# A change to a kernel

A Trainium2 kernel in raw Bass. Each change is traced through the code before it is run; then its result is given, and at the end why.

## The inputs

From the reference program:

~~~python
kernel_name = 'mk_audio_tower_d1_tok_audfeat768_r4_3a4d3a'
~~~

The reference program's inputs, by name, type and shape:

~~~text
x: float32 [8, 750, 192]
L0_tok_w_dw: float32 [192, 1, 7]
L0_tok_b_dw: float32 [192]
L0_tok_w_pw: float32 [192, 192, 1]
L0_tok_b_pw: float32 [192]
L0_tok_gamma: float32 [192]
L0_tok_beta: float32 [192]
L0_attn_w_qkv: float32 [192, 768]
L0_attn_temp: float32 [12, 1]
L0_attn_w_out: float32 [768, 192]
L0_attn_b_out: float32 [192]
L0_ffn_g1: float32 [192]
L0_ffn_b1: float32 [192]
L0_ffn_g2: float32 [192]
L0_ffn_b2: float32 [192]
L0_ffn_Wr: float32 [192]
L0_ffn_br: float32 []
L0_ffn_Wq: float32 [192, 192]
L0_ffn_bq: float32 [192]
L0_ffn_Wk: float32 [192, 192]
L0_ffn_bk: float32 [192]
L0_ffn_Wv: float32 [192, 192]
L0_ffn_bv: float32 [192]
L0_ffn_Wo: float32 [192, 192]
L0_ffn_bo: float32 [192]
L0_ffn_Wm: float32 [192, 192]
L0_ffn_bm: float32 [192]
L0_ffn_W1: float32 [192, 768]
L0_ffn_bf1: float32 [768]
L0_ffn_W2: float32 [768, 192]
L0_ffn_bf2: float32 [192]
~~~

## The kernel

This version passes the check below. Parts that the changes do not touch are left out, as marked.

~~~python
import concourse.bass as bass
from concourse import mybir
from contextlib import ExitStack
B, S, D, K = 8, 750, 192, 7
N = S // 2
P, T = 125, 3
C, CT = 96, 2
H1, IT = 12, 6
KF = N // 2 + 1
KL = D // 2 + 1
DV = D + 2
NE = N + 1
SEL = int(round(0.15 * N))
Q = 64
EPS = 1e-5
class Signal:
    def __init__(self, sem, per_batch):
        self.sem, self.per_batch = sem, per_batch
    def of(self, b, j=None):
        return self.sem, b * self.per_batch + (self.per_batch if j is None else j)
    def before(self, b, j=None):
        j = self.per_batch if j is None else j
        return self.sem, b * self.per_batch + (j - self.per_batch)
def audio_tower(nc, dram, out):
    fp32, bf16, fp32r = mybir.dt.float32, mybir.dt.bfloat16, mybir.dt.float32r
    ALU, ACT, AX = mybir.AluOpType, mybir.ActivationFunctionType, mybir.AxisListType
    with ExitStack() as ctx:
        def sb(name, shape, dt=fp32):
            return ctx.enter_context(nc.sbuf_tensor(name, shape, dt))
        def signal(name, per_batch=1):
            return Signal(ctx.enter_context(nc.semaphore(name)), per_batch)
# ... lines 32 to 38 left out
        w_qkv = sb("w_qkv_sb", [C, 2, CT, IT * 128], fp32r)
# ... lines 40 to 44 left out
        w_k = sb("w_k_sb", [C, 2, CT, D], fp32r)
        b_k = sb("b_k_sb", [C, CT])
        w_v = sb("w_v_sb", [C + 1, 2, CT, DV], fp32r)
        w_q = sb("w_q_sb", [C + 1, CT, D])
        w_o = sb("w_o_sb", [C + 1, CT, D])
        w_m = sb("w_m_sb", [C + 1, CT, D])
        w_mp = sb("w_mp", [C + 1, 2, CT, D], fp32r)
# ... lines 52 to 57 left out
        w_1 = sb("w_1_sb", [C, 2, CT, IT * 128], fp32r)
# ... lines 59 to 66 left out
        n2T = sb("n2T", [C, 2, CT, NE], fp32r)
# ... lines 68 to 70 left out
        scratch = sb("scratch", [128, 2, CT * NE])
        fc = scratch[0:C, 0].rearrange("c (t n) -> c t n", n=NE)
        fs = scratch[0:C, 1].rearrange("c (t n) -> c t n", n=NE)
        sines = even[:, :, 0:KL]
        xh = even
        xhT = sb("xhT", [C, 2, CT, NE], fp32r)
# ... lines 77 to 80 left out
        w_s = sb("w_s", [128, IT, NE])
        w_sq = sb("w_sq", [128, IT, NE])
# ... lines 83 to 85 left out
        lg = sb("lg", [128, NE])
        lgm = sb("lgm", [128, 4])
        pi = sb("pi", [128, NE])
        pi_high = sb("pi_high", [128, NE], fp32r)
        pi_parts = sb("pi_parts", [128, NE], fp32r)
        u = w_sq
        junk = sb("junk", [128, 2, NE])
# ... lines 93 to 98 left out
        nT = sb("nT", [C + 1, 2, CT, NE], fp32r)
        kT = sb("kT", [C, CT, NE])
        v = sb("v", [P, T, D])
        sexp = sb("sexp", [P, T])
        less = sb("less", [P, T, NE], bf16)
        putT = sb("putT", [Q, NE])
# ... lines 105 to 115 left out
        probs = sb("probs", [128, IT, NE])
        head_sel32 = probs[:, :, 0:128]
        w_k32 = kT[:].rearrange("c t n -> c (t n)")[:, 0:CT * D].rearrange("c (t d) -> c t d", d=D)
        w_v32 = v[0:C + 1].rearrange("c t n -> c (t n)")[:, 0:CT * (D + 1)].rearrange("c (t d) -> c t d", d=D + 1)
        probsT = sb("probsT", [P, IT, T, 128])
        spreader = sb("spreader", [128, IT, 32])
        cx0 = sb("cx0", [C, CT, Q])
        cx1 = sb("cx1", [C, CT, Q])
# ... lines 124 to 129 stand in the diff
        gelu = sb("gelu", [128, IT, NE])
        res_f = sb("res_f", [P, T, D])
        y_out = res_f
        xb = ctx.enter_context(nc.psum_tensor("xb", [128, 2, 512], fp32))
        yb = ctx.enter_context(nc.psum_tensor("yb", [128, 2, 512], fp32))
        zb = ctx.enter_context(nc.psum_tensor("zb", [128, 4, 512], fp32))
        taps_in = signal("taps_in", 16)
        first_in = signal("first_in", 16)
        x_ready = signal("x_ready", 16)
        dft_in = signal("dft_in", 16)
        norm_in = signal("norm_in", 16)
        qkv_in = signal("qkv_in", 16)
        head_in = signal("head_in", 16)
# ... lines 143 to 149 stand in the diff
        fa_ready, fcs_done = signal("fa_ready"), signal("fcs_done")
        y_ready, sines_done, spec_done = signal("y_ready", 2), signal("sines_done"), signal("spec_done")
        bn1, ag1, ve1, rs1 = signal("bn1"), signal("ag1"), signal("ve1"), signal("rs1")
        lnt_done, h0_done = signal("lnt_done", T), signal("h0_done", T)
        bn2, ag2, ve2, rs2 = signal("bn2"), signal("ag2"), signal("ve2"), signal("rs2")
        xh_done, xhT_ready, xhT_high, xhT_done = signal("xh_done", T), signal("xhT_ready"), signal("xhT_high", CT), signal("xhT_done", CT)
        qkv_ready, sq_done = signal("qkv_ready", IT), signal("sq_done", IT)
# ... lines 157 to 189 left out
        w1_ready, gelu_done = signal("w1_ready", IT), signal("gelu_done", IT)
        w2_ready, y_done, stored = signal("w2_ready", 2), signal("y_done", 2), signal("stored", 16)
# ... lines 192 to 196 left out
        def pieces(dst, name, cols=slice(None)):
            dst = dst if isinstance(dst, bass.AP) else dst[:]
            n = dst.shape[0]
            cut = n - n % 16
            src = dram[name]
            return [(dst[r0:r1, cols], src[r0:r1, cols]) for r0, r1 in ((0, cut), (cut, n)) if r1 > r0]
        firsts = pieces(w_pw, "w_pw") + pieces(dw[C:C + 1, 0, :], "ones_row")
        dfts = pieces(dft_n, "dft_n") + pieces(dft_d, "dft_d")
        norms = pieces(ident, "ident") + pieces(rows, "rows", slice(0, 2))
        qkvs = pieces(w_qkv32, "w_qkv")
        heads = (pieces(head_mask, "head_mask") + pieces(temp, "temp") + pieces(head_sel32, "head_sel") + pieces(low_rows, "low_rows")
                 + pieces(rows, "rows", slice(2, 8)))
        rests = [x for dst, name in (
# ... lines 210 to 219 stand in the diff
            step(2, 1, 0, 3)
            with eng.Fori(3, B - 1) as i:
                step(i, i - 1, i - 2, i + 1)
            step(B - 1, B - 2, B - 3, None)
            step(None, B - 1, B - 2, None)
            step(None, None, B - 1, None)
        def frames(t):
            return xb[0:P, t] if t < 2 else zb[0:P, 3]
        def score_bank(j):
# ... lines 229 to 234 stand in the diff
            sp.dma_start(x_in[:], dram["x"][0]).then_inc(x_ready.sem, 16)
            for dst, src in firsts:
                sp.dma_start(dst, src).then_inc(first_in.sem, 16)
            for dst, src in dfts:
                sp.dma_start(dst, src).then_inc(dft_in.sem, 16)
            for dst, src in norms:
                sp.dma_start(dst, src).then_inc(norm_in.sem, 16)
            for dst, src in qkvs:
                sp.dma_start(dst, src).then_inc(qkv_in.sem, 16)
            for dst, src in heads:
                sp.dma_start(dst, src).then_inc(head_in.sem, 16)
            def load(b):
                sp.wait_ge(*dw_done.before(b))
                sp.dma_start(x_in[:], dram["x"][b]).then_inc(x_ready.sem, 16)
# ... lines 249 to 255 stand in the diff
                if not first(b):
                    done, ring = (v if isinstance(v, int) else sp.snap(v) for v in (done, ring))
                    sp.wait_ge(stored.sem, ring)
                sp.wait_ge(y_done.sem, done)
                sp.wait_ge(first_in.sem, FIRST)
                sp.dma_start(out[b].rearrange("(t p) d -> p t d", p=P), y_out[:]).then_inc(stored.sem, 16)
            load(2)
            load(3)
            load(4)
            store(0)
            with sp.Fori(3, B - 2) as i:
# ... lines 267 to 275 stand in the diff
            dve.memset(ones_bf[:], 1.0).then_inc(consts.sem, 1)
            dve.memset(nr[:, :, D + 1:D + 2], 1.0).then_inc(consts.sem, 1)
            dve.memset(w_s[:, :, N:NE], 1.0).then_inc(consts.sem, 1)
            dve.wait_ge(taps_in.sem, 16)
            def stats(src, buffers, bn):
                for t in range(T):
                    ins = dve.bn_stats(buffers[0][:, t, :], src[:, t, :])
# ... lines 283 to 292 left out
            def depthwise(b, k0, k1):
                if b is None:
# ... lines 295 to 299 left out
                for k in range(k0, k1):
                    for c in range(CT):
                        src = x_in[:, c, k:k + S]
                        if k == 0:
                            ins = dve.tensor_scalar(dw[0:C, c, :], src, w_dw[:, c, 0:1], w_dw[:, c, K:K + 1], ALU.mult, ALU.add)
                        else:
                            dve.wait_ge(*dw_done.of(b, CT * (k - 1) + c + 1))
                            ins = dve.scalar_tensor_tensor(out=dw[0:C, c, :], in0=src, scalar=w_dw[:, c, k:k + 1],
                                                           in1=dw[0:C, c, :], op0=ALU.mult, op1=ALU.add)
                        ins.then_inc(dw_done.sem, 1)
            def depthwise_first():
                dve.wait_ge(*x_ready.of(0))
                for t in range(T):
# ... lines 313 to 315 left out
                    for k in range(K):
                        for c in range(CT):
                            src, dst = x_in[:, c, k + f0:k + f1], dw[0:C, c, f0:f1]
                            if k == 0:
                                ins = dve.tensor_scalar(dst, src, w_dw[:, c, 0:1], w_dw[:, c, K:K + 1], ALU.mult, ALU.add)
                            else:
                                dve.wait_ge(sem, base + CT * (k - 1) + c + 1)
# ... lines 323 to 328 stand in the diff
                for t in range(T):
                    dve.wait_ge(*relu_done.of(b, t + 1))
                    src = frames(t)
                    dve.scalar_tensor_tensor(out=pooled_h[:, t, :], in0=src[:, D:2 * D], scalar=0.0, in1=even[:, t, :],
                                             op0=ALU.max, op1=ALU.max).then_inc(pool_done.sem, 1)
            def spectrum_stats(b):
                if first(b):
# ... lines 336 to 342 left out
                dve.tensor_tensor(res[:, :, KL:D], cosines[:, :, KL - 2:0:-1], sines[:, :, KL - 2:0:-1], ALU.subtract)\
# ... lines 344 to 346 left out
            def spectrum_center(b):
                aggregate(b, ln1, bn1, ag1)
                plus_eps(ln1, ve1)
                for t in range(T):
                    dve.scalar_tensor_tensor(out=res[:, t, :], in0=res[:, t, :], scalar=ln1[1][:, t, 0:1], in1=rows[:, 0, :],
                                             op0=ALU.subtract, op1=ALU.mult).then_inc(lnt_done.sem, 1)
# ... lines 353 to 362 left out
            def second_norm(b):
# ... lines 364 to 366 left out
                for t in range(T):
                    dve.tensor_scalar(xh[:, t, :], res[:, t, :], ln2[1][:, t, 0:1], ln2[3][:, t:t + 1],
                                      ALU.subtract, ALU.mult).then_inc(xh_done.sem, 1)
            def front_input(b):
                for c in range(CT):
                    dve.wait_ge(*xhT_high.of(b, c + 1))
                    dve.tensor_tensor(xhT[:, 1, c, 0:N], xb[0:C, c, 0:N], xhT[:, 0, c, 0:N], ALU.subtract).then_inc(xhT_done.sem, 1)
# ... lines 374 to 384 left out
            def token_max(b):
                dve.wait_ge(*lg_ready.of(b))
                dve.tensor_reduce(lgm[:, 0:1], xb[:, 0, 0:N], AX.X, ALU.max, negate=True).then_inc(lmax_done.sem, 1)
            def token_softmax(b):
# ... lines 389 to 392 left out
                dve.tensor_scalar(pi[:, 0:N], lg[:, 0:N], lgm[:, 2:3], None, ALU.mult).then_inc(pi_steps.sem, 1)
                dve.wait_ge(*pi_steps.of(b, 2))
                dve.reciprocal(pi[:, N:NE], lgm[:, 3:4]).then_inc(pi_steps.sem, 1)
# ... lines 396 to 402 left out
            def token_products(b, j0, j1):
                for j in range(j0, j1):
                    dve.wait_ge(*pib_ready.of(b, j + 1))
                    dve.tensor_tensor(u[:, j, :], w_s[:, j, :], xb[:, j % 2, 0:NE], ALU.mult).then_inc(u_done.sem, 1)
# ... lines 407 to 410 left out
            def dots_of(b, j):
                dve.wait_ge(*u_done.of(b, j + 1))
                dve.tensor_tensor_reduce(out=junk[:, j % 2, 0:N], in0=u[:, j, 0:N], in1=w_s[:, j, 0:N], scale=1.0, scalar=0.0,
                                         op0=ALU.mult, op1=ALU.add, accum_out=dots[:, j:j + 1]).then_inc(dots_done.sem, 1)
            def scaled_weights(b):
                if first(b):
                    dve.wait_ge(rest_in.sem, REST)
                dve.wait_ge(*dots_done.of(b))
                dve.tensor_tensor(natt[:], dots[:], u[:, :, N], ALU.mult).then_inc(att_steps.sem, 1)
# ... lines 420 to 426 left out
            def third_norm(b):
                dve.wait_ge(*hb_done.of(b))
                for k, (t0, t1) in enumerate(((0, 2), (2, 3))):
                    dve.wait_ge(*o_ready.of(b, k + 1))
                    dve.tensor_tensor(res[:, t0:t1, :], xb[0:P, k, 0:D * (t1 - t0)].rearrange("p (t d) -> p t d", d=D),
                                      res[:, t0:t1, :], ALU.add).then_inc(h1_done.sem, 1)
# ... lines 433 to 440 left out
                for t in range(T):
                    dve.scalar_tensor_tensor(out=nr[:, t, 0:D], in0=res[:, t, :], scalar=ln3[1][:, t, 0:1], in1=rows[:, 3, :],
                                             op0=ALU.subtract, op1=ALU.mult).then_inc(nrt_done.sem, 1)
# ... lines 444 to 449 left out
            def block_input(b):
                if not first(b):
                    dve.wait_ge(*h2_done.before(b))
                for t in range(T):
                    dve.tensor_scalar(zed[:, t, :], res[:, t, :], ln3[1][:, t, 0:1], rs34[:, 0, t:t + 1],
                                      ALU.subtract, ALU.mult).then_inc(z_done.sem, 1)
            def pooled_row(b):
                dve.wait_ge(*pwm_high.of(b))
                dve.tensor_tensor(w_mp[C:C + 1, 1, 1, :], w_m[C:C + 1, 1, :], w_mp[C:C + 1, 0, 1, :], ALU.subtract)\
                   .then_inc(pwm_low.sem, 1)
            def routed_input(b):
                dve.wait_ge(*nT_high.of(b))
                dve.tensor_tensor(nT[0:C, 1, :, 0:N], zb[0:C, 0:2, 0:N], nT[0:C, 0, :, 0:N], ALU.subtract).then_inc(nT_done.sem, 1)
            def score_row(b):
                dve.wait_ge(*sc_row_high.of(b))
                dve.tensor_tensor(nT[C:C + 1, 1, 1, 0:N], zb[C:C + 1, 2, 0:N], nT[C:C + 1, 0, 1, 0:N], ALU.subtract)\
# ... lines 466 to 471 left out
            def ranks(b):
# ... lines 473 to 478 left out
                for t in range(T):
                    if t > 0:
                        dve.tensor_scalar(less[:, t, 0:P * t], zb[0:P, 2, 0:P * t], nr[:, t, D:D + 1], None, ALU.is_gt)
                    if t < T - 1:
                        dve.tensor_scalar(less[:, t, P * t + P:N], zb[0:P, 2, P * t + P:N], nr[:, t, D:D + 1], None, ALU.is_ge)
# ... lines 484 to 500 left out
            def slots(b):
# ... lines 502 to 504 left out
                dve.tensor_scalar(putT[:, 0:N], zb[0:Q, 3, 0:N], slot[:], None, ALU.is_equal).then_inc(putT_done.sem, 1)
# ... lines 506 to 513 left out
            def attention_max(b, j):
# ... lines 515 to 517 left out
                dve.tensor_reduce(nmax[:, j:j + 1], score_bank(j)[:, 0:N], AX.X, ALU.max, negate=True).then_inc(qmax_done.sem, 1)
# ... lines 519 to 537 left out
            def attention_out(b):
# ... lines 539 to 542 left out
                dve.tensor_tensor(att[:], zb[0:Q, 1, 0:D], msel[:], ALU.subtract).then_inc(att_done.sem, 1)
            def fifth_norm(b):
# ... lines 545 to 547 left out
                for k, (t0, t1) in enumerate(((0, 2), (2, 3))):
                    dve.wait_ge(*mix_ready.of(b, k + 1))
                    dve.tensor_tensor(h2[:, t0:t1, :], zb[0:P, 2 + k, 0:D * (t1 - t0)].rearrange("p (t d) -> p t d", d=D),
                                      zed[:, t0:t1, :], ALU.add).then_inc(h2_done.sem, 1)
# ... lines 552 to 557 left out
                for t in range(T):
                    dve.scalar_tensor_tensor(out=n2[:, t, :], in0=h2[:, t, :], scalar=ln5[1][:, t, 0:1], in1=rows[:, 5, :],
                                             op0=ALU.subtract, op1=ALU.mult).then_inc(n2t_done.sem, 1)
# ... lines 561 to 564 left out
                    dve.scalar_tensor_tensor(out=n2[:, t, :], in0=n2[:, t, :], scalar=ln5[3][:, t:t + 1], in1=rows[:, 6, :],
                                             op0=ALU.mult, op1=ALU.add).then_inc(n2_done.sem, 1)
            def forward_input(b):
                dve.wait_ge(*n2T_high.of(b))
                dve.tensor_tensor(n2T[:, 1, :, 0:N], zb[0:C, 0:2, 0:N], n2T[:, 0, :, 0:N], ALU.subtract).then_inc(n2T_done.sem, 1)
            def result(b, i):
                if i == 0:
# ... lines 572 to 584 stand in the diff
                depthwise(w, *taps[0])
                if middle:
                    scores(q)
                    ranks(q)
                if front:
                    spectrum_stats(p)
                if middle:
                    slots(q)
                    pooled_tokens(q)
                if front:
# ... lines 595 to 597 left out
                if front:
                    spectrum_norm(p)
                if middle:
                    score_row(q)
                if front:
                    second_norm(p)
                if middle:
# ... lines 605 to 610 stand in the diff
                    if middle:
                        attention_max(q, j)
                    if j in (1, 3, 5):
                        depthwise(w, *taps[1 + j // 2])
                if front:
                    token_norms(p)
                    if first(p):
                        dve.tensor_copy(head_sel[:], head_sel32).then_inc(consts.sem, 1)
                depthwise(w, *taps[4])
                if front:
# ... lines 621 to 623 left out
                if front:
# ... lines 625 to 628 left out
                if front:
                    token_products(p, 3, 5)
                if middle:
                    attention_out(q)
                if front:
                    token_products(p, 5, 6)
                    scaled_weights(p)
                if middle:
                    fifth_norm(q)
# ... lines 638 to 649 stand in the diff
            pipeline(dve, step)
# ... lines 651 to 670 stand in the diff
            def step(p, q, r, w):
                if p is not None:
                    power(p, ln1[3], ln1[2], ve1, rs1)
                if p is not None:
                    power(p, ln2[3], ln2[2], ve2, rs2)
                if p is not None:
                    if first(p):
# ... lines 678 to 690 stand in the diff
                    power(p, rs34, ve34, ve3, rs3)
                if q is not None:
                    pool.wait_ge(*h2_done.of(q))
                    pool.wait_ge(*hz_done.of(q))
                    if not first(q):
                        pool.wait_ge(*stored.before(q))
                    pool.tensor_tensor(res_f[:], res_q[:], h2[:], ALU.add).then_inc(h12_done.sem, 1)
                if p is not None:
# ... lines 699 to 702 left out
            pipeline(pool, step)
        @block.scalar
        def _(act):
            def relu(b):
                if not first(b):
                    act.wait_ge(*xhT_ready.before(b))
                for t in range(T):
# ... lines 710 to 715 stand in the diff
                    act.wait_ge(*o_ready.before(b))
                act.activation(fc[:, :, 0:KF], xb[0:C, :, 0:KF], ACT.Copy)
                act.activation(fs[:, :, 0:KF], xb[0:C, :, KF:2 * KF], ACT.Copy)
                act.activation(fc[:, :, KF:N], xb[0:C, :, KF - 1:0:-1], ACT.Copy)
                act.activation(fs[:, :, KF:N], xb[0:C, :, 2 * KF - 1:KF:-1], ACT.Copy, scale=-1.0).then_inc(fcs_done.sem, 1)
            def spectrum_sines(b):
                act.wait_ge(*y_ready.of(b, 1))
                act.activation(sines, xb[0:P, 1, 0:T * KL].rearrange("p (t l) -> p t l", l=KL), ACT.Copy).then_inc(sines_done.sem, 1)
# ... lines 724 to 730 stand in the diff
                    act.activation(xhT[:, 0, c, 0:N], xb[0:C, c, 0:N], ACT.Copy).then_inc(xhT_high.sem, 1)
                if first(b):
                    act.wait_ge(consts.sem, FILLS)
            def squares(b, j):
                act.wait_ge(*qkv_ready.of(b, j + 1))
                if j == 0 and not first(b):
                    act.wait_ge(*dots_done.before(b))
                    act.wait_ge(*o_ready.before(b))
                act.activation(w_s[:, j, 0:N], xb[:, j % 2, 0:N], ACT.Copy)
                act.activation(w_sq[:, j, 0:N], xb[:, j % 2, 0:N], ACT.Square, accum_out=nrm[:, j:j + 1]).then_inc(sq_done.sem, 1)
            def token_exp(b):
                act.wait_ge(*lmax_done.of(b))
                act.activation(lg[:, 0:N], xb[:, 0, 0:N], ACT.Exp, bias=lgm[:, 0:1], accum_out=lgm[:, 1:2]).then_inc(lexp_done.sem, 1)
            def scaled_weights(b):
                if first(b):
                    act.wait_ge(rest_in.sem, REST)
                act.wait_ge(*att_steps.of(b))
                for j in range(3):
                    ins = act.activation(w_oa[:, j, :], w_out[:, j, :], ACT.Copy, scale=natt[:, j:j + 1])
                ins.then_inc(woa_act_done.sem, 1)
            def routed_input(b):
                act.wait_ge(*nT_ready.of(b))
# ... lines 753 to 759 stand in the diff
                if not first(b):
                    act.wait_ge(*ql_ready.before(b))
                for c in range(CT):
                    ins = act.activation(kT[:, c, 0:N], zb[0:C, 2 + c, 0:N], ACT.Identity, bias=b_k[:, c:c + 1])
                ins.then_inc(kT_done.sem, 1)
                for k, (t0, t1) in enumerate(((0, 2), (2, 3))):
                    src = zb[0:P, k, 0:DV * (t1 - t0)].rearrange("p (t d) -> p t d", d=DV)
# ... lines 767 to 769 left out
                    act.activation(sexp[:, t0:t1], src[:, :, D], ACT.Exp, scale=-1.0).then_inc(sexp_done.sem, 1)
                for k, (t0, t1) in enumerate(((0, 2), (2, 3))):
                    src = zb[0:P, k, 0:DV * (t1 - t0)].rearrange("p (t d) -> p t d", d=DV)
                    act.activation(v[:, t0:t1, :], src[:, :, 0:D], ACT.Copy).then_inc(v_done.sem, 1)
            def score_row(b):
                act.wait_ge(*less_done.of(b))
                act.activation(nT[C:C + 1, 0, 1, 0:N], zb[C:C + 1, 2, 0:N], ACT.Copy).then_inc(sc_row_high.sem, 1)
            def pooled_row(b):
# ... lines 778 to 780 left out
                act.activation(w_m[C:C + 1, 1, :], zb[0:1, 1, 64:64 + D], ACT.Copy).then_inc(pwm_done.sem, 1)
                act.wait_ge(*pwm_done.of(b))
                act.activation(w_mp[C:C + 1, 0, 1, :], w_m[C:C + 1, 1, :], ACT.Copy).then_inc(pwm_high.sem, 1)
            def slots(b):
                act.wait_ge(*put_ready.of(b))
                act.activation(put[:], zb[0:P, 0, 0:T * Q].rearrange("p (t q) -> p t q", q=Q), ACT.Copy).then_inc(put_done.sem, 1)
            def selected(b):
                act.wait_ge(*ns_ready.of(b))
                act.activation(nsT[0:C, 0, :], zb[0:C, 3, 0:Q], ACT.Copy)
                act.activation(nsT[:, 1, :], zb[0:C + 1, 3, Q:2 * Q], ACT.Copy).then_inc(ns_done.sem, 1)
            def selected_mix(b):
                act.wait_ge(*ms_ready.of(b))
                if not first(b):
                    act.wait_ge(*att_done.before(b))
                act.activation(msel[:], zb[0:Q, 1, 0:D], ACT.Copy).then_inc(ms_done.sem, 1)
# ... lines 796 to 802 stand in the diff
                act.activation(probs[:, j, 0:N], score_bank(j)[:, 0:N], ACT.Exp, bias=nmax[:, j:j + 1],
                               accum_out=psum_p[:, j:j + 1]).then_inc(prob_done.sem, 1)
            def turned(b, j):
                act.wait_ge(*prT_ready.of(b, j + 1))
                act.activation(probsT[:, j, :, :], zb[0:P, 2 + j % 2, 0:T * 128].rearrange("p (t q) -> p t q", q=128),
                               ACT.Copy).then_inc(prT_done.sem, 1)
            def context(b):
                act.wait_ge(*pv_ready.of(b))
                if not first(b):
                    act.wait_ge(*cx1_done.before(b))
                even_rows = zb[0:C, 0, 0:4 * Q].rearrange("c (k a q) -> c k a q", k=CT, a=2)[:, :, 0, :]
                act.activation(cx0[:], even_rows, ACT.Copy, scale=parity[:, 0:1]).then_inc(cx0_done.sem, 1)
# ... lines 815 to 821 stand in the diff
            def gelus(b, j):
                act.wait_ge(*w1_ready.of(b, j + 1))
                if j == 0 and not first(b):
                    act.wait_ge(*w2_ready.before(b))
                act.activation(gelu[:, j, 0:N], yb[:, j % 2, 0:N], ACT.Gelu, bias=b_1[:, j:j + 1]).then_inc(gelu_done.sem, 1)
            def step(p, q, r, w):
# ... lines 828 to 833 stand in the diff
                    spectrum_parts(p)
                if middle:
                    keys_values(q)
                if last and middle:
# ... lines 838 to 843 stand in the diff
                    gelus(r, 0)
                    gelus(r, 1)
                    gelus(r, 2)
                if middle:
                    slots(q)
                if last:
                    gelus(r, 3)
# ... lines 851 to 853 left out
                if last:
# ... lines 855 to 858 left out
                if front:
                    front_input(p)
                if last and middle:
                    act.activation(table_hint[:], ones[0:1, 0:1], ACT.Exp)
                for j in range(IT):
                    if middle:
                        exponentials(q, j)
                    if front:
# ... lines 867 to 872 left out
                if front:
# ... lines 874 to 876 left out
                if front:
# ... lines 878 to 882 left out
        def _(pe):
            mm = pe.matmul
            def transposes(src, dst):
                for c in range(CT):
                    for t in range(T):
                        ins = pe.transpose(dst[0:C, c, tok(t)], src[:, t, chan(c)], ident[0:P, 0:P])
# ... lines 889 to 894 left out
            def pointwise(b, q):
# ... lines 896 to 898 left out
                for t in range(T):
# ... lines 900 to 904 left out
                    if t == 2 and q is not None and not first(q):
# ... lines 906 to 926 left out
                            ins = mm(xb[0:P, r, KL * t:KL * t + KL], f[:, c, tok(t)], dft_d[:, r, c, :], start=(c == 0), stop=(c == 1))
                    ins.then_inc(y_ready.sem, 1)
            def front_input(b):
                if first(b):
                    pe.wait_ge(norm_in.sem, NORM)
                pe.wait_ge(*xh_done.of(b))
                transposes(xh, xb).then_inc(xhT_ready.sem, 1)
# ... lines 934 to 940 stand in the diff
                    if j == 0:
                        pe.wait_ge(*xhT_done.of(b, c + 1))
                    ins = split_product(xb[:, j % 2, 0:NE], w_qkv[:, :, c, 128 * j:128 * j + 128], xhT[:, :, c, :], c == 0, c == 1)
                ins.then_inc(qkv_ready.sem, 1)
            def token_logits(b):
                pe.wait_ge(*rhead_done.of(b))
                for j in range(IT):
                    g = j % 4
                    ins = mm(xb[32 * g:32 * g + 32, 0, 0:N], rhead[:, j, :], w_sq[:, j, 0:N], start=(j < 4), stop=(j + 4 >= IT))
                ins.then_inc(lg_ready.sem, 1)
            def spread(b, j):
                if j == 0:
                    if first(b):
                        pe.wait_ge(consts.sem, SELECTORS)
# ... lines 955 to 957 left out
                mm(xb[:, j % 2, 0:NE], head_sel[:, j, :], pi_parts[:], start=True, stop=True).then_inc(pib_ready.sem, 1)
# ... lines 959 to 965 left out
                    if t:
                        ins.then_inc(o_ready.sem, 1)
            def routed_input(b):
                pe.wait_ge(*nr_done.of(b))
                if not first(b):
                    pe.wait_ge(*n2T_done.before(b))
# ... lines 972 to 978 stand in the diff
                if not first(b):
                    pe.wait_ge(*h2_done.before(b))
                for k in range(CT):
                    for c in range(CT):
                        ins = split_product(zb[0:C, 2 + k, 0:NE], w_k[:, :, c, chan(k)], nT[0:C, :, c, :], c == 0, c == 1)
                ins.then_inc(k_ready.sem, 1)
                for t in range(T):
                    o = zb[0:P, t // 2, DV * (t % 2):DV * (t % 2) + DV]
                    split_product(o, nT[:, :, 0, tok(t)], w_v[:, :, 0, :], True, False)
                    ins = split_product(o, nT[0:C, :, 1, tok(t)], w_v[0:C, :, 1, :], False, True)
# ... lines 989 to 1006 left out
            def pooled_row(b):
                pe.wait_ge(*pl_done.of(b))
                for c in range(CT):
                    ins = mm(zb[0:1, 1, 64:64 + D], pl[:, c:c + 1], w_m[0:C, c, :], start=(c == 0), stop=(c == 1))
                ins.then_inc(pwm_ready.sem, 1)
            def ranks(b):
                pe.wait_ge(*less_done.of(b))
                for t in range(T):
                    ins = mm(zb[0:Q, 3, 0:N], ones_bf[:], less[:, t, 0:N], start=(t == 0), stop=(t == T - 1))
# ... lines 1016 to 1028 left out
            def selected_products(b):
# ... lines 1030 to 1036 left out
                for c in range(CT):
                    ins = mm(zb[0:Q, 1, 0:D], nsT[:, c, :], w_m[:, c, :], start=(c == 0), stop=(c == 1))
                ins.then_inc(ms_ready.sem, 1)
            def logits(b, c, r):
# ... lines 1041 to 1045 left out
                if r is not None:
                    pe.wait_ge(*gelu_done.of(r, IT - 1 + c))
                for i in range(3):
                    rows32 = slice(32 * i, 32 * i + 32)
                    ins = mm(score_bank(3 * c + i)[:, 0:N], qb[rows32, c, :, :].rearrange("p h q -> p (h q)"), kT[rows32, c, 0:N],
# ... lines 1051 to 1080 left out
            def mixed(b, t):
                if t == 0:
                    pe.wait_ge(*pwm_low.of(b))
                for c in range(CT):
                    split_product(zb[0:P, 2 + t // 2, D * (t % 2):D * (t % 2) + D], nT[:, :, c, tok(t)], w_mp[:, :, c, :], c == 0, False)
# ... lines 1086 to 1088 left out
                ins = mm(zb[0:P, 2 + t // 2, D * (t % 2):D * (t % 2) + D], putT[:, tok(t)], att[:], start=False, stop=True)
                if t:
                    ins.then_inc(mix_ready.sem, 1)
            def forward_input(b):
                pe.wait_ge(*n2_done.of(b))
                transposes(n2, zb).then_inc(n2T_ready.sem, 1)
            def forward_up(b, j):
# ... lines 1096 to 1102 stand in the diff
                if j >= 2:
                    pe.wait_ge(*gelu_done.of(b, j - 1))
                for c in range(CT):
# ... lines 1106 to 1123 stand in the diff
                    forward_up(r, 0)
                if middle:
                    routed_input(q)
                if front:
                    over_tokens(p)
                if middle:
                    keys_values(q, p)
                if last:
                    forward_up(r, 1)
                if middle:
                    score_sums(q)
                if front:
# ... lines 1136 to 1139 left out
                if last:
                    forward_up(r, 2)
                    forward_up(r, 3)
# ... lines 1143 to 1145 left out
                if last:
                    forward_up(r, 4)
# ... lines 1148 to 1150 left out
                if last:
                    forward_up(r, 5)
                if middle:
                    selected_products(q)
                if front:
                    front_input(p)
                if middle:
                    logits(q, 0, r)
                for j in range(IT):
                    if front:
                        qkv(p, j)
                    if middle:
                        if j == 2:
# ... lines 1164 to 1170 stand in the diff
                    token_logits(p)
                if middle:
                    turn(q, IT - 1)
# ... lines 1174 to 1180 stand in the diff
                        spread(p, 2 * c)
                        spread(p, 2 * c + 1)
                if middle:
                    context(q)
                    mixed(q, 0)
                if front:
                    spread(p, 4)
                if middle:
                    mixed(q, 2)
# ... lines 1190 to 1196 stand in the diff
                    replaced(q, 0)
# ... lines 1198 to 1210 stand in the diff
    import concourse.bacc as bacc
    from concourse.bass_utils import run_bass_kernel_spmd as run
    f = np.float32
    a = {k: np.asarray(v) for k, v in inputs.items()}
    def tiles(w, p):
        return np.ascontiguousarray(w.reshape(-1, p, w.shape[-1]).transpose(1, 0, 2))
    def with_row(w, row):
        extra = np.stack([row, np.zeros_like(row)])[None]
        return np.concatenate([tiles(w, C), extra], 0)
    x = np.zeros((B, CT, C, S + 6), f)
    x[:, :, :, 3:3 + S] = a["x"].transpose(0, 2, 1).reshape(B, CT, C, S)
    n, k, d = np.arange(N), np.arange(KF), np.arange(D)
    turn_n = 2 * np.pi * ((n[:, None] * k) % N) / N
# ... lines 1224 to 1231 left out
    data = {
# ... lines 1233 to 1241 left out
        "w_qkv": tiles(a["L0_attn_w_qkv"], C),
# ... lines 1243 to 1247 left out
        "w_k": tiles(a["L0_ffn_Wk"], C),
        "b_k": a["L0_ffn_bk"].reshape(CT, C).T,
        "w_v": with_row(np.concatenate([a["L0_ffn_Wv"], a["L0_ffn_Wr"][:, None]], 1),
# ... lines 1251 to 1253 left out
        "w_m": with_row(a["L0_ffn_Wm"], a["L0_ffn_bm"]),
# ... lines 1255 to 1260 left out
        "w_1": tiles(a["L0_ffn_W1"], C),
# ... lines 1262 to 1267 left out
    for name, value in data.items():
# ... lines 1269 to 1271 left out
        dram[name] = nc.dram_tensor(f"in_{name}", value.shape, mybir.dt.float32, kind="ExternalInput").ap()
    out = nc.dram_tensor("out_0", (B, N, D), mybir.dt.float32, kind="ExternalOutput").ap()
    audio_tower(nc, dram, out)
    result = run(nc, [arrays], core_ids=[0])
    return result.results[0]["out_0"]
~~~

## The check

Each version is built for the chip and then run in the instruction-level simulator with its race detector on. The run must end, and the outputs must be finite and agree with the reference within bounds. A version can fail by a data race, a semaphore race, a deadlock, NaN or inf, wrong values, a read of memory that it has not written, or a refusal by the build. The simulator fills memory that was never written with NaN and refuses most reads of bytes that still belong to an earlier tile.

## Change 1, to the kernel above

~~~diff
--- before.py
+++ after.py
@@ -124,6 +124,7 @@
         cxT = sb("cxT", [C + 1, CT, Q])
         att = sb("att", [Q, D])
         w_qkv32 = probsT[0:C].rearrange("c j t q -> c (j t q)")[:, 0:CT * IT * 128].rearrange("c (t i) -> c t i", t=CT)
+        w_1_32 = w_qkv32
         n2 = sb("n2", [P, T, D])
         h2 = sb("h2", [P, T, D])
         table_hint = sb("table_hint", [1, 1])
@@ -143,7 +144,7 @@
         rest_in = signal("rest_in", 16)
         w_1_in = signal("w_1_in", 16)
         consts = signal("consts")
-        split = signal("split")
+        pads, highs, lows = signal("pads"), signal("highs"), signal("lows")
         dw_done = signal("dw_done", CT * (K))
         dw_part = signal("dw_part", CT * K * (T - 1))
         pw_ready, relu_done, pool_done = signal("pw_ready", T), signal("relu_done", T), signal("pool_done", T)
@@ -210,10 +211,12 @@
             (w_out, "w_out"), (w_k32, "w_k"), (w_v32, "w_v"), (w_m, "w_m"), (w_2, "w_2"), (w_q, "w_q"), (w_o, "w_o"),
             (b_k, "b_k"), (q_mask, "q_mask"), (parity, "parity"), (pair, "pair"), (fold, "fold"), (later, "later"), (slot, "slot"), (b_1, "b_1"),
             (nsT[C:C + 1, 0, :], "ones_q"), (cxT[C:C + 1, 0, :], "ones_q2")) for x in pieces(dst, name)]
-        MEMSETS, WEIGHTS = 5, 5
-        SPLIT = MEMSETS + 2 * WEIGHTS
+        PADS, WEIGHTS = 6, 5
         FILLS, SELECTORS = 5, 6
         FIRST, DFT, NORM, QKV, HEAD, REST = (16 * len(x) for x in (firsts, dfts, norms, qkvs, heads, rests))
+        def split_parts(k):
+            weight, parts = ((w_qkv32, w_qkv), (w_1_32, w_1), (w_k32, w_k), (w_v32, w_v), (w_m[:], w_mp))[k]
+            return weight, parts[:, 0, :, 0:weight.shape[-1]], parts[:, 1, :, 0:weight.shape[-1]]
         def pipeline(eng, step):
             step(0, None, None, 1)
             step(1, 0, None, 2)
@@ -229,6 +232,8 @@
             return (zb[:, 0], zb[:, 1], yb[:, 0], yb[:, 1], zb[:, 0], zb[:, 1])[j]
         def first(b):
             return isinstance(b, int) and b == 0
+        def ends(b):
+            return isinstance(b, int) and b == B - 1
         @block.sync
         def _(sp):
             sp.dma_start(w_dw[:], dram["w_dw"]).then_inc(taps_in.sem, 16)
@@ -249,7 +254,7 @@
             load(1)
             for dst, src in rests:
                 sp.dma_start(dst, src).then_inc(rest_in.sem, 16)
-            sp.wait_ge(split.sem, MEMSETS + 2)
+            sp.wait_ge(lows.sem, 1)
             sp.dma_start(w_qkv32, dram["w_1"]).then_inc(w_1_in.sem, 16)
             def store(b):
                 done, ring = y_done.of(b)[1], stored.before(b)[1]
@@ -267,9 +272,12 @@
                 load(i + 2)
                 store(i - 2)
             store(B - 4)
-            for b in range(B - 3, B):
+            for b in range(B - 3, B - 1):
                 store(b)
-            sp.wait_ge(*stored.of(B - 1))
+            for k, (t0, t1) in enumerate(((0, 2), (2, 3))):
+                sp.wait_ge(*y_done.of(B - 1, k + 1))
+                sp.dma_start(out[B - 1].rearrange("(t p) d -> p t d", p=P)[:, t0:t1], y_out[:, t0:t1, :]).then_inc(stored.sem, 16)
+            sp.wait_ge(stored.sem, 16 * B + 16)
         @block.vector
         def _(dve):
             dve.memset(ones[:], 1.0).then_inc(consts.sem, 1)
@@ -323,6 +331,10 @@
                                 ins = dve.scalar_tensor_tensor(out=dst, in0=src, scalar=w_dw[:, c, k:k + 1], in1=dst,
                                                                op0=ALU.mult, op1=ALU.add)
                             ins.then_inc(sem, 1)
+            def split_low(k):
+                weight, high, low = split_parts(k)
+                dve.wait_ge(highs.sem, 1 if k == 0 else WEIGHTS)
+                dve.tensor_tensor(low, weight, high, ALU.subtract).then_inc(lows.sem, 1)
             def pool_pairs(b):
                 if not first(b):
                     dve.wait_ge(*fa_ready.before(b))
@@ -572,13 +584,16 @@
                     dve.wait_ge(*h12_done.of(b))
                 t0, t1 = ((0, 2), (2, 3))[i]
                 dve.wait_ge(*w2_ready.of(b, i + 1))
-                dve.tensor_tensor(y_out[:, t0:t1, :], yb[0:P, i, 0:D * (t1 - t0)].rearrange("p (t d) -> p t d", d=D),
+                src = yb[0:P, i, 0:D * (t1 - t0)].rearrange("p (t d) -> p t d", d=D) if not ends(b) else zb[0:P, t0:t1, 0:D]
+                dve.tensor_tensor(y_out[:, t0:t1, :], src,
                                   res_f[:, t0:t1, :], ALU.add).then_inc(y_done.sem, 1)
             def step(p, q, r, w):
                 front, middle, last = p is not None, q is not None, r is not None
-                taps = ((0, 0), (0, 2), (2, 3), (3, 3), (3, 5), (5, 7)) if first(p) else ((0, 3), (3, 4), (4, 5), (5, 6), (6, 7), (7, 7))
+                taps = ((0, 4), (4, 5), (5, 6), (6, 7), (7, 7), (7, 7)) if first(p) else ((0, 3), (3, 4), (4, 5), (5, 6), (6, 7), (7, 7))
                 if front:
                     pool_pairs(p)
+                if first(p):
+                    split_low(0)
                 if middle:
                     block_input(q)
                     routed_input(q)
@@ -605,6 +620,9 @@
                     queries(q)
                 if front:
                     front_input(p)
+                if first(p):
+                    for k in range(1, WEIGHTS):
+                        split_low(k)
                 if middle:
                     pooled_row(q)
                 for j in range(IT):
@@ -638,12 +656,15 @@
                     fifth_norm_end(q)
                 if last:
                     result(r, 0)
+                if last and (front or not middle):
                     result(r, 1)
                 depthwise(w, *taps[5])
                 if front:
                     third_norm(p)
                 if middle:
                     forward_input(q)
+                if last and middle and not front:
+                    result(r, 1)
                 if front:
                     third_norm_end(p)
             depthwise_first()
@@ -651,20 +672,13 @@
         @block.gpsimd
         def _(pool):
             pool.memset(half3[:], -0.5).then_inc(consts.sem, 1)
-            pool.memset(xhT[:].bitcast(fp32), 0.0).then_inc(split.sem, 1)
-            pool.memset(n2T[:].bitcast(fp32), 0.0).then_inc(split.sem, 1)
-            pool.memset(nT[:].bitcast(fp32), 0.0).then_inc(split.sem, 1)
-            pool.memset(w_v[:].bitcast(fp32), 0.0).then_inc(split.sem, 1)
-            pool.wait_ge(split.sem, 4)
-            pool.memset(nT[C:C + 1, 0, 0, :].bitcast(fp32), 1.0).then_inc(split.sem, 1)
-            def split_weight(k, parts, weight):
-                high, low = (parts[:, i, ..., 0:weight.shape[-1]] if len(weight.shape) == 3 else parts[:, i] for i in range(2))
-                pool.tensor_copy(high, weight).then_inc(split.sem, 1)
-                pool.wait_ge(split.sem, MEMSETS + 2 * k + 1)
-                pool.tensor_tensor(low, weight, high, ALU.subtract).then_inc(split.sem, 1)
-            pool.wait_ge(consts.sem, FILLS)
-            pool.wait_ge(qkv_in.sem, QKV)
-            split_weight(0, w_qkv, w_qkv32)
+            for tokens in (xhT, n2T, nT):
+                pool.memset(tokens[:, :, :, N:NE].bitcast(fp32), 0.0).then_inc(pads.sem, 1)
+            pool.memset(w_v[:, :, :, D + 1:DV].bitcast(fp32), 0.0).then_inc(pads.sem, 1)
+            pool.wait_ge(pads.sem, 4)
+            pool.memset(nT[C:C + 1, 0, 0, 0:N].bitcast(fp32), 1.0).then_inc(pads.sem, 1)
+            pool.wait_ge(pads.sem, 5)
+            pool.memset(nT[C:C + 1, 1, 0, 0:N].bitcast(fp32), 0.0).then_inc(pads.sem, 1)
             def power(b, out_, in_, ve, rs):
                 pool.wait_ge(*ve.of(b))
                 pool.tensor_tensor(out_[:], in_[:], half3[:] if len(in_.shape) == 3 else half3[:, 0, :], ALU.pow).then_inc(rs.sem, 1)
@@ -678,13 +692,6 @@
                         pool.wait_ge(head_in.sem, HEAD)
                     pool.wait_ge(*xh_done.of(p))
                     pool.tensor_tensor(res[:], res[:], rows[:, 2:3, :].to_broadcast([P, T, D]), ALU.add).then_inc(hb_done.sem, 1)
-                if first(p):
-                    pool.wait_ge(rest_in.sem, REST)
-                    pool.wait_ge(w_1_in.sem, 16)
-                    split_weight(1, w_1, w_qkv32)
-                    split_weight(2, w_k, w_k32)
-                    split_weight(3, w_v, w_v32)
-                    split_weight(4, w_mp, w_m[:])
                 if q is not None:
                     power(q, ln5[3], ln5[2], ve5, rs5)
                 if p is not None:
@@ -710,6 +717,9 @@
                     act.wait_ge(*pw_ready.of(b, t + 1))
                     src = frames(t)
                     act.activation(even[:, t, :], src[:, 0:D], ACT.Relu).then_inc(relu_done.sem, 1)
+            def split_high(k):
+                weight, high, _ = split_parts(k)
+                act.activation(high, weight, ACT.Copy).then_inc(highs.sem, 1)
             def spectrum_parts(b):
                 act.wait_ge(*fa_ready.of(b))
                 if not first(b):
@@ -724,7 +734,7 @@
             def front_input(b):
                 act.wait_ge(*xhT_ready.of(b))
                 if first(b):
-                    act.wait_ge(split.sem, MEMSETS)
+                    act.wait_ge(pads.sem, PADS)
                 else:
                     act.wait_ge(*qkv_ready.before(b))
                 for c in range(CT):
@@ -753,7 +763,8 @@
                 if not first(b):
                     act.wait_ge(*mix_ready.before(b))
                 else:
-                    act.wait_ge(split.sem, SPLIT)
+                    act.wait_ge(pads.sem, PADS)
+                    act.wait_ge(lows.sem, WEIGHTS)
                 act.activation(nT[0:C, 0, :, 0:N], zb[0:C, 0:2, 0:N], ACT.Copy).then_inc(nT_high.sem, 1)
             def keys_values(b):
                 act.wait_ge(*k_ready.of(b))
@@ -796,7 +807,8 @@
             def exponentials(b, j):
                 act.wait_ge(*qmax_done.of(b, j + 1))
                 if j == 0 and first(b):
-                    act.wait_ge(split.sem, SPLIT)
+                    act.wait_ge(pads.sem, PADS)
+                    act.wait_ge(lows.sem, WEIGHTS)
                 elif j == 0:
                     act.wait_ge(*prT_ready.before(b))
                     act.wait_ge(*rsum_done.before(b))
@@ -815,7 +827,7 @@
             def forward_input(b):
                 act.wait_ge(*n2T_ready.of(b))
                 if first(b):
-                    act.wait_ge(split.sem, MEMSETS)
+                    act.wait_ge(pads.sem, PADS)
                 else:
                     act.wait_ge(*w1_ready.before(b))
                 act.activation(n2T[:, 0, :, 0:N], zb[0:C, 0:2, 0:N], ACT.Copy).then_inc(n2T_high.sem, 1)
@@ -828,6 +840,9 @@
                 front, middle, last = p is not None, q is not None, r is not None
                 if front:
                     relu(p)
+                if first(p):
+                    act.wait_ge(qkv_in.sem, QKV)
+                    split_high(0)
                 if middle:
                     routed_input(q)
                 if front:
@@ -838,6 +853,12 @@
                     act.activation(table_hint[:], ones[0:1, 0:1], ACT.Gelu)
                 if front:
                     spectrum_sines(p)
+                if first(p):
+                    act.wait_ge(rest_in.sem, REST)
+                    for k in range(2, WEIGHTS):
+                        split_high(k)
+                    act.wait_ge(w_1_in.sem, 16)
+                    split_high(1)
                 if middle:
                     score_row(q)
                 if last:
@@ -934,7 +955,8 @@
             def qkv(b, j):
                 if j == 0:
                     if first(b):
-                        pe.wait_ge(split.sem, MEMSETS + 2)
+                        pe.wait_ge(pads.sem, PADS)
+                        pe.wait_ge(lows.sem, 1)
                 if j >= 2:
                     pe.wait_ge(*sq_done.of(b, j - 1))
                 for c in range(CT):
@@ -972,7 +994,8 @@
                 transposes(nr, zb).then_inc(nT_ready.sem, 1)
             def keys_values(b, p):
                 if first(b):
-                    pe.wait_ge(split.sem, SPLIT)
+                    pe.wait_ge(pads.sem, PADS)
+                    pe.wait_ge(lows.sem, WEIGHTS)
                 pe.wait_ge(*nT_done.of(b))
                 if p is not None:
                     pe.wait_ge(*pool_done.of(p))
@@ -1096,7 +1119,7 @@
                 if j == 0:
                     pe.wait_ge(*n2T_done.of(b))
                     if first(b):
-                        pe.wait_ge(split.sem, SPLIT)
+                        pe.wait_ge(lows.sem, WEIGHTS)
                         pe.wait_ge(*prob_done.of(b))
                     else:
                         pe.wait_ge(*y_done.before(b))
@@ -1106,18 +1129,28 @@
                     ins = split_product(yb[:, j % 2, 0:NE], w_1[:, :, c, 128 * j:128 * j + 128], n2T[:, :, c, :], c == 0, c == 1)
                 ins.then_inc(w1_ready.sem, 1)
             def forward_down(b, t, j, q=None):
-                if t + j == 0:
-                    if q is not None:
+                if t == 0:
+                    if j == 0 and q is not None:
                         pe.wait_ge(*prob_done.of(q))
-                    pe.wait_ge(*gelu_done.of(b))
-                    if first(b):
+                    if j == 0 and first(b):
                         pe.wait_ge(rest_in.sem, REST)
-                o = yb[0:P, t // 2, D * (t % 2):D * (t % 2) + D]
+                    pe.wait_ge(*gelu_done.of(b, j + 1))
+                o = zb[0:P, t, 0:D] if ends(b) else yb[0:P, t // 2, D * (t % 2):D * (t % 2) + D]
                 ins = mm(o, gelu[:, j, tok(t)], w_2[:, j, :], start=(j == 0), stop=(j == IT - 1))
                 if t and j == IT - 1:
                     ins.then_inc(w2_ready.sem, 1)
+            def last_forward(b):
+                for j in range(IT + 2):
+                    if j < IT:
+                        forward_up(b, j)
+                    if j >= 2:
+                        for t in range(T):
+                            forward_down(b, t, j - 2)
             def step(p, q, r, w):
                 front, middle, last = p is not None, q is not None, r is not None
+                if not middle and not front:
+                    last_forward(r)
+                    return
                 if front:
                     pointwise(p, q)
                 if last:
@@ -1164,7 +1197,7 @@
                             logits(q, 1, r)
                         if j:
                             turn(q, j - 1)
-                if last:
+                if last and front:
                     for j in range(IT):
                         forward_down(r, 0, j, q)
                 if front:
@@ -1174,7 +1207,7 @@
                 for c in range(CT):
                     if middle:
                         values(q, c)
-                    if last:
+                    if last and front:
                         for j in range(3 * c, 3 * c + 3):
                             forward_down(r, 1, j)
                     if front:
@@ -1190,7 +1223,7 @@
                     attention_out(q)
                 if front:
                     spread(p, 5)
-                if last:
+                if last and front:
                     forward_down(r, 2, 0)
                     forward_down(r, 2, 1)
                 if middle:
@@ -1198,13 +1231,20 @@
                     mixed(q, 1)
                     replaced(q, 1)
                     replaced(q, 2)
-                if last:
+                if last and front:
                     for j in range(2, IT):
                         forward_down(r, 2, j)
                 if front:
                     token_out(p)
+                if last and not front:
+                    for t in range(2):
+                        for j in range(IT):
+                            forward_down(r, t, j, q)
                 if middle:
                     forward_input(q)
+                if last and not front:
+                    for j in range(IT):
+                        forward_down(r, 2, j)
             pipeline(pe, step)
 def kernel(**inputs):
     import numpy as np
~~~

### Trace

1. Hunks in order.
- `w_1_32 = w_qkv32`: a second name for the `probsT` staging bytes.
- `split` becomes `pads`, `highs`, `lows`; `PADS, WEIGHTS = 6, 5`; new `split_parts(k)` and `ends(b)`.
- SP: the `w_1` load waits `lows >= 1`; batch 7 is stored in two DMAs on `stored`, final wait `16 * B + 16`.
- DVE: new `split_low(k)`; `result` reads `zb` for batch 7; new `taps` for step 0; `result(r, 1)` moves in step (None, 7, 6).
- Pool: whole-tensor memsets shrink to pad columns and two `nT` rows; `split_weight` and its waits on `consts`, `qkv_in`, `rest_in`, `w_1_in` go.
- ACT: new `split_high(k)`; `split` waits become `pads` and `lows` waits.
- PE: the same wait changes; `forward_down` waits `gelu_done` per `j`, writes `zb[0:P, t]` for batch 7; new `last_forward`; reordering in step (None, 7, 6).

2. Counts. Pool increments `pads` 3 + 1 + 1 + 1 = 6 = `PADS`. Its own waits for 4 and 5 come when exactly 4 and 5 increments are issued. `highs` gets one increment for k = 0, then k = 2, 3, 4, 1. Can `highs >= 1` be met by another increment? The PSUM page of the Trainium skill ("PSUM — Partial Sum Buffer") states that the ScalarE and VectorE queues are strict FIFO, and `spectrum_parts(0)` and `spectrum_sines(0)` stand between `split_high(0)` and `split_high(2)`, the latter behind waits on PE. `highs >= 5` needs all five. `lows >= 1` is `split_low(0)`: the next increments wait `highs >= 5`, which needs `split_high(1)`, which needs `w_1_in`, which needs `lows >= 1`. The first increment is therefore unique.

3. A cycle in step 0? ACT: `relu(0)`, `qkv_in`, `split_high(0)`. DVE: `pool_pairs(0)`, `split_low(0)` (needs only `highs >= 1`). SP then loads `w_1`; it stands after `load(1)`, whose wait `dw_done.before(1)` = 14 concerns `depthwise_first`, ahead of step 0. ACT waits `w_1_in` after `spectrum_sines(0)`, runs `split_high(1)`, then `front_input(0)`. DVE `front_input(0)` needs `xhT_high`, which ACT raises after its fifth high copy, so `split_low(1..4)` find `highs` = 5 already. No ring forms.

4. Staging buffer. The `w_1` DMA overwrites `w_qkv32`. Its readers are `split_high(0)` and `split_low(0)`; `sp.wait_ge(lows.sem, 1)` follows both, since the low waited on the high. DVE reads of DMA-written bytes are ordered through ACT's waits `qkv_in`, `rest_in`, `w_1_in` and then `highs`. Later overwrites of the aliases: `kT` and `v` by ACT `keys_values(0)`, `probsT` by `turned(0, j)`, `w_m[C:C+1, 1]` by `pooled_row(0)`. All come after `act.wait_ge(lows.sem, WEIGHTS)` in `routed_input(0)`, the first middle function of step 1. DVE's `pooled_row(0)` write to `w_mp[C:C+1, 1, 1]` waits `pwm_high`, downstream of that same wait.

5. Shrunken memsets: who writes what is read? `xhT[:, :, c, :]` and `n2T[:, :, c, :]`: columns 0:375 of both halves come from `front_input` or `forward_input` on ACT and DVE, column 375 from the pad memset. `nT[0:C, :, c, :]`: likewise. Row 96 with c = 0, read by `nT[:, :, 0, tok(t)]` over columns below 375: high is set to 1, low to 0 by the two new memsets. On PE, row 96 with c = 1 is read only in `mixed`, after `score_row` writes high on ACT and low on DVE; `keys_values` uses `nT[0:C, :, 1, ...]`. `w_v`: columns 0:193 of 97 rows come from the split, column 193 from the memset `D + 1:DV`. Every read range has a writer.

6. Operands. ACT Copy and DVE subtract writing fp32r with an fp32r second input already occur in `front_input`, as `act.activation(xhT[:, 0, c, 0:N], ...)` and `dve.tensor_tensor(xhT[:, 1, ...])`. In `split_low` both inputs are SBUF and start at partition 0, so the quadrant warning in "VectorE: DVE Perf Modes" is not triggered. Shapes match: [96, 2, 768], [96, 2, 192], [97, 2, 193], [97, 2, 192]. `ends(b)` sees ints 0, 5, 6 and 7 outside the `Fori`; inside it `r` is a register value and gives False. SBUF does not grow.

7. `taps` for step 0 covers 0:4, 4:5, 5:6, 6:7, all seven in order, 14 increments per batch.

8. Per-`j` `gelu_done` wait for ordinary batches. `forward_down(r, 0, j)` writes bank `yb[0]`, which `gelus(r, 0/2/4)` read. With front, `logits(q, 1, r)` at j = 2 waits `gelu_done.of(r, IT - 1 + 1)` = all six before any `forward_down`. Every step with front and last also has middle, and step (None, 7, 6) runs the same loop under `middle`. The weaker wait is covered.

9. Step (None, 7, 6). PE now runs `forward_down(6, 0..1, j, 7)` late, after `prob_done.of(7)`, then `forward_input(7)` into `zb[0:2]`, then t = 2 into `yb[1]`. `w2_ready` rises after t = 1 and after t = 2. DVE: `fifth_norm_end(7)` raises `n2_done`, `result(6, 0)` waits `w2_ready` 1, `forward_input(7)` waits ACT's `n2T_high`, then `result(6, 1)`. PE's t = 0, 1 need nothing from those, and `forward_input(7)` needs only `n2_done`, raised earlier. While DVE reads `yb[0]`, PE writes `zb[0:2]` and `yb[1]`: different banks.

10. `last_forward(7)`. j = 0: `forward_up` waits `n2T_done.of(7)` and `y_done.before(7)` = 14, so `yb` is free and the reads of `zb[0:C, 0:2]` by ACT and DVE are finished. j = 2: `forward_up(7, 2)` waits `gelu_done` 1, then `forward_down(7, t, 0)` opens groups in `zb` banks 0, 1, 2, one bank each, so no `start=True` clears another group's bits; `forward_up` uses `yb` only. Bank 2 was last read by `fifth_norm(7)`, ahead of `n2_done.of(7)`, which PE waited on. j = 7: `forward_down(7, t, 5)` waits all six gelus. `gelus(7, 0)` waits `w2_ready.before(7)` = 14, raised in the previous step. DVE `result(7, 0)` reads `zb[0:P, 0:2, 0:D]` after `w2_ready` 15, while PE may still write bank 2; `result(7, 1)` waits 16. Banks stay disjoint.

11. Stores. Pool's `stored.before(7)` = 112 precedes `h12_done.of(7)`, which `result(7, 0)` waits on, so neither final DMA is issued before store 6 has landed and the count 112 has one meaning. The two final DMAs share `stored`; the warning in "DMA: Bandwidth & Descriptors" concerns partial counts, and the only wait is the total 112 + 32 = 144 = `16 * B + 16`. Their ranges t 0:2 and 2:3 are disjoint.

12. Removed waits. Pool's `consts >= FILLS` covered `half3` before `power`; ACT-side and DVE-side users are untouched. For the Pool read of `half3` in `power(0, ...)`, the remaining waits are `pads` 4 and 5, on memsets issued after the `half3` memset, and `ve1`. Whether DVE waits `consts` ahead of `ve1` lies in lines left out. The removed wait is a real loss of a direct edge, though each Q7 core reads the partitions it filled itself. Pool's `rest_in` and `w_1_in` waits served only the removed splits.

13. Weighing. No certain fault shows in the printed lines. The riskiest access is the `w_1` DMA over `w_qkv32`, closed by `sp.wait_ge(lows.sem, 1)`; next is batch 7 accumulating in `zb`, closed by `n2T_done.of(b)` in `forward_up`. The open doubt is the `half3` write and read on Pool, which would surface as a data race. The version is expected to pass.

Verdict before the run: it passes the check (chance of passing: 66 in 100).

### Result

The version failed with a data race.

~~~text
RaceCondition: Serialization hazard (Pool instruction with Q7 core 0 writing SBUF partitions 96-111 then Pool instruction with Q7 core 6 writing SBUF partitions 96-111): the earlier instruction is Pool instruction #11 and engine Pool is only synchronized with Pool instructions through #10 when the current instruction issues; two Q7 cores both reading, or both writing, the same 16 SBUF partitions at the same time can corrupt data and hang the Pool engine (seen on trn2 hardware). Make the Pool engine wait for the earlier instruction's completion before it issues the current one.
Earlier instruction:
I-1668 :  PL Memset wait:S[pads]>=5 out=[dt.float32@nT_set+145136:[[1504, 1], [1, 375]]] mode=Const constant=0  update:S[pads]++1
Current instruction:
I-1670 :  PL TensorTensor wait:S[ve1]>=1 out=[dt.float32@rs1_set:[[3, 125], [1, 3]]] in=[dt.float32@ve1_set:[[3, 125], [1, 3]], dt.float32@half3_set:[[6, 125], [1, 3]]] op=AluOpType.pow  update:S[rs1]++1
~~~

## Trying a fix

The earlier instruction is the last pad memset, `pool.memset(nT[C:C + 1, 1, 0, 0:N]...)`, Pool instruction #11, which itself waits `pads >= 5`. Its operand starts at partition 96, and cores are counted from the operand's start, so core 0 writes there. The current instruction is the first `power(0, ...)`, writing `rs1` over 125 partitions from 0, so core 6 writes partitions 96-111. Its only wait is `ve1 >= 1`, which says nothing of #11; the wait for 5 reaches only #10. The change set this off by adding that memset and removing the `split_weight` waits that followed the old one. A Pool wait for the sixth `pads` increment repairs it here. Directly behind the memset it guards every later Pool instruction; the earlier row memset already stands between the waits for 4 and 5.

~~~diff
--- before.py
+++ after.py
@@ -680,4 +680,5 @@
             pool.wait_ge(pads.sem, 5)
             pool.memset(nT[C:C + 1, 1, 0, 0:N].bitcast(fp32), 0.0).then_inc(pads.sem, 1)
+            pool.wait_ge(pads.sem, PADS)
             def power(b, out_, in_, ve, rs):
                 pool.wait_ge(*ve.of(b))
~~~

`PADS` is 6, and Pool issues exactly six `pads` increments before the new wait, each depending only on earlier Pool work, so the wait ends and no cycle arises. It orders #11 before every `power`. The message counts synchronization through #10, which takes in the first `half3` memset as well. What remains is a second fault hidden by this early stop: the left-out Pool lines that lost `rest_in`, or the new order around batch 7. Passing is more likely than not. Chance of passing: 82 in 100.

The patched version passed the check.

The run confirms that the wait for the sixth `pads` increment removes the reported hazard and that the check finds no second fault; the patched version was not run on a chip. The patch cures the fault, since Pool now waits for the memset to complete. It gives up only the overlap of that memset with the Pool instructions after it, once at setup, and keeps every part of the change.

## Why change 1 failed

The Trainium skill ("GPSIMD Engine Reference") states that consecutive Pool instructions are no barrier between cores. The message adds the deciding rule: two cores may not write the same 16 partitions unordered, here even in different tensors. In the passing kernel the first `split_weight` followed the row-96 memset; its copy touches partitions 0-95 only, and its wait for `MEMSETS + 2 * k + 1` = 6 covered that memset before any `power`.

The trace in hindsight. Step 2 noted "Its own waits for 4 and 5 come when exactly 4 and 5 increments are issued" and never asked what on Pool waits for the sixth. Step 12 listed `consts`, `rest_in` and `w_1_in`, but missed the wait on `split` inside the deleted `split_weight`. It looked for conflicts through shared bytes and relied on each core reading the partitions that it filled itself. Step 13's "No certain fault shows in the printed lines" is false: the last pad memset, the wait for only five increments before it and `power`, whose one wait is on `ve1`, are all printed.

The code hinted otherwise: `pool.wait_ge(pads.sem, 5)` separates two memsets of disjoint bytes, each row-96 memset has a wait before it, and the last had none after it.

The `half3` doubt of steps 12 and 13 was no fault: the message has Pool synchronized through #10, likely the 1.0 memset, which follows the `half3` memset, and the patched version keeps those lines and passes. The counts 14, 112 and 144 recount correctly.

To carry over. When a change deletes Pool instructions, list the same-engine waits inside them too, and check each Pool instruction against its new Pool neighbour. The cores are counted from each operand's start partition, so operands that start at different partitions can put two cores on the same 16 partitions. Where two Pool instructions do that and both read or both write there, even in different tensors, the later one must be ordered after the completion of the earlier one.
